# A change to a kernel

A Trainium2 kernel in raw Bass. Each change is traced through the code before it is run; then its result is given, and at the end why.

## The inputs

The reference program's inputs, by name, type and shape:

~~~text
L0_attn_x: float32 [1, 4096, 256]
L0_attn_W_in: float32 [4384, 256]
L0_attn_b_in: float32 [4384]
L0_attn_conv_w: float32 [2304, 4]
L0_attn_dt_bias: float32 [32]
L0_attn_A_log: float32 [32]
L0_attn_D: float32 [32]
L0_attn_norm_w: float32 [2048]
L0_attn_W_out: float32 [256, 2048]
L0_attn_b_out: float32 [256]
L0_ffn_w_gate: float32 [16, 256]
L0_ffn_w1_e: float32 [16, 128, 256]
L0_ffn_w3_e: float32 [16, 128, 256]
L0_ffn_w2_e: float32 [16, 256, 128]
L0_ffn_w1_s: float32 [256, 256]
L0_ffn_w3_s: float32 [256, 256]
L0_ffn_w2_s: float32 [256, 256]
L1_attn_Wq: float32 [256, 256]
L1_attn_gq: float32 [256]
L1_attn_bq: float32 [256]
L1_attn_Wk: float32 [256, 256]
L1_attn_gk: float32 [256]
L1_attn_bk: float32 [256]
L1_attn_Wv: float32 [256, 256]
L1_attn_gv: float32 [256]
L1_attn_bv: float32 [256]
L1_attn_Wp: float32 [256, 256]
L1_attn_bp: float32 [256]
L1_ffn_Wg: float32 [8, 256]
L1_ffn_W1: float32 [8, 512, 256]
L1_ffn_W2: float32 [8, 512, 256]
L1_ffn_W3: float32 [8, 256, 512]
~~~

## The kernel

This version passes the check below. Parts that the changes do not touch are left out, as marked.

~~~python
import numpy as np
import concourse.bass as bass
from concourse import mybir
from contextlib import ExitStack
F32 = mybir.dt.float32
I32 = mybir.dt.int32
ALU = mybir.AluOpType
ACT = mybir.ActivationFunctionType
AX = mybir.AxisListType
ds = bass.ds
P = 128
S, D = 4096, 256
# ... lines 13 to 18 left out
H, HP, N = 32, 64, 128
INTER = H * HP
CH = INTER // P
CC = CH + 2
TAPS = 4
TB = 2
BLK = TB * P
NB = S // BLK
NQ = 4
HQ = H // NQ
CQ = CH // NQ
GW = HQ * HP
STEPS = TB * NQ
# ... lines 32 to 35 left out
E0, K0, F0, GR0, TG0 = 16, 4, 128, 4, 2
# ... lines 37 to 56 left out
    def inside(self, total):
        return 0 <= self.n < total
# ... lines 59 to 62 left out
def pipeline(total, drain, body):
    for n in range(total + drain):
        body(Step(n))
def reached(eng, sem, step, ring=0, per=1):
    at = step.back(ring)
    if at.n >= 0:
        eng.wait_ge(sem, at.n * per + per)
def landed(eng, sems, step, ring=0):
    at = step.back(ring)
# ... lines 72 to 75 left out
        self.eng, self.sem, self.count = eng, sem, 0
# ... lines 77 to 80 left out
def bcast(ap, n):
    return ap.unsqueeze(2).to_broadcast([ap.shape[0], ap.shape[1], n])
def middle(ap, n):
    return ap.unsqueeze(1).to_broadcast([ap.shape[0], n, ap.shape[1]])
# ... lines 85 to 107 left out
def constants(nc, top, sem):
    sb = lambda n, s, d=F32: top.enter_context(nc.sbuf_tensor(n, s, d))
    k = {
        "ident": sb("ident", [P, P]),
        "upto": sb("upto", [P, P]),
        "before": sb("before", [P, P]),
# ... lines 114 to 116 left out
    with nc.Block() as block:
        @block.gpsimd
        def _(pool):
            nc.gpsimd.memset(k["ident"][:], 0.0).then_inc(zeroed, 1)
            nc.gpsimd.memset(k["upto"][:], 1.0).then_inc(zeroed, 1)
# ... lines 122 to 130 left out
class Shared:
    def __init__(self, nc, ctx, sem, xnT, w13s, w2s, sh_dram):
        sb = lambda n, s, d=F32: ctx.enter_context(nc.sbuf_tensor("f_" + n, s, d))
# ... lines 134 to 141 left out
    def up(self, pe, j):
        g, c = divmod(j, 2)
        for bank, off, done, kept in ((self.h1, 0, self.s_up1, self.s_silu), (self.h3, FS, self.s_up3, self.s_kept)):
            if j:
                pe.wait_ge(kept, j)
# ... lines 147 to 187 left out
def norm_phase(nc, sem, tag, k, xs, x_dram, xnT, rows, w_small, small, ns, loads, blank, xn, s_row, bias_dt, u, z, s_weights):
    ctx = ExitStack()
    sb = lambda n, s, d=F32: ctx.enter_context(nc.sbuf_tensor(tag + n, s, d))
    ps = lambda n: ctx.enter_context(nc.psum_tensor(tag + n, [P, GT], F32))
    with ctx:
# ... lines 193 to 204 left out
        with nc.Block() as block:
            @block.sync
            def _(sp):
# ... lines 208 to 211 left out
                def step(s):
# ... lines 213 to 218 left out
            def _(dve):
# ... lines 220 to 234 left out
                def invert(part):
                    at = slice(part * T // PARTS, (part + 1) * T // PARTS)
# ... lines 237 to 240 left out
                def step(s):
# ... lines 242 to 254 left out
                    if q.inside(NG):
                        reached(dve, s_q, q)
                        nc.vector.tensor_copy(small[:, ds(q.n * BIG, BIG), :],
                                              q_ps[:].rearrange("p (t c) -> p t c", t=BIG)[:, :, 0:ns]).then_inc(s_qc, 1)
                pipeline(NG, LATE, step)
            @block.gpsimd
            def _(pool):
# ... lines 262 to 265 left out
                for g in range(NG):
                    at = slice(g * BIG, (g + 1) * BIG)
                    pool.wait_ge(s_qc, g + 1)
                    link(v.tensor_tensor(u[:, at, :], small[:, at, E0:SM0], middle(bias_dt[:, 0, :], BIG), ALU.add))
# ... lines 270 to 272 left out
            def _(act):
                def root(part):
                    at = slice(part * T // PARTS, (part + 1) * T // PARTS)
                    act.wait_ge(s_small, 7 * part + 7)
                    nc.scalar.activation(tmp[:, at], var[:, at], ACT.Sqrt).then_inc(s_std, 1)
                def step(s):
# ... lines 279 to 281 left out
                    if g.inside(NG):
                        reached(act, s_t, g)
                        for c in range(KD):
                            ins = nc.scalar.activation(xnT[:, c, ds(g.n * GT, GT)], t_ps[c][:], ACT.Copy)
# ... lines 286 to 294 left out
                pipeline(NG, 2, step)
            @block.tensor
            def _(pe):
                def step(s):
# ... lines 299 to 307 left out
                    if p.inside(NG):
                        reached(pe, s_pc, p, 1)
                        reached(pe, s_tc, p)
                        for c in range(KD):
                            ins = nc.tensor.matmul(p_ps[:], w_small[:, c, :], xnT[:, c, ds(p.n * GT, GT)],
# ... lines 313 to 322 left out
                pipeline(NG, 3, step)
def ranks(nc, link, dst, src, n, buf):
    v = nc.vector
    for e in range(n):
        one = src[:, :, e:e + 1]
        if e + 1 < n:
            ins = v.tensor_tensor(buf[:, :, e + 1:, e], one.to_broadcast([P, T, n - 1 - e]), src[:, :, e + 1:], ALU.is_ge)
        if e:
            ins = v.tensor_tensor(buf[:, :, :e, e], one.to_broadcast([P, T, e]), src[:, :, :e], ALU.is_gt)
    link(ins)
    link(v.tensor_reduce(dst, buf[:], AX.X, ALU.add))
def route_phase(nc, sem, k, small, posi, pay, etab_i, decay, s_blank, s_row, shared):
    ctx = ExitStack()
    e_n, k_n, nt = E0, K0, NT0
    M = E0 // GR0
    C8 = TG0 * M
    sb = lambda n, s, d=F32: ctx.enter_context(nc.sbuf_tensor("r0_" + n, s, d))
    ps = lambda n: ctx.enter_context(nc.psum_tensor("r0_" + n, [P, GT], F32))
    with ctx, Semaphores(nc, sem) as own:
        sc, sel, wgt, rank, pos, tmp, incl = (sb(n, [P, T, e_n]) for n in ("sc", "sel", "wgt", "rank", "pos", "rtmp", "incl"))
        cmp = sb("cmp", [P, T, C8, C8])
        gs, grank, pair, allowed, cum = (sb(n, [P, T, GR0]) for n in ("gs", "grank", "pair", "gsel", "gcum"))
# ... lines 345 to 347 left out
        row = sb("row", [P, T])
# ... lines 349 to 362 left out
        with nc.Block() as block:
# ... lines 364 to 371 left out
                    nc.tensor.matmul(within[:, 0:W], k["before"][:], flat, start=True, stop=True)
# ... lines 373 to 388 left out
            def _(dve):
# ... lines 390 to 392 left out
                extra["middle"](dve)
                s4 = sc[:].rearrange("p t (g m) -> p t g m", m=M)
                link(v.tensor_tensor(gs[:], s4[:, :, :, 0], s4[:, :, :, 1], ALU.add))
                for a, b in ((0, 2), (0, 3), (1, 2), (1, 3), (2, 3)):
                    link(v.tensor_tensor(pair[:], s4[:, :, :, a], s4[:, :, :, b], ALU.add))
                    link(v.tensor_tensor(gs[:], gs[:], pair[:], ALU.max))
# ... lines 399 to 414 left out
                for j, dst in enumerate((r4, w4)):
# ... lines 416 to 423 left out
                link(v.tensor_reduce(row[:], wgt[:], AX.X, ALU.add))
                link(v.tensor_scalar(row[:], row[:], 1e-6, None, ALU.add))
                link(v.reciprocal(row[:], row[:]))
                link(v.tensor_tensor(wgt[:], wgt[:], bcast(row[:], e_n), ALU.mult))
# ... lines 428 to 441 left out
                link(v.scalar_tensor_tensor(pos[:], middle(base[:], T), float(P), pos[:], ALU.mult, ALU.add))
# ... lines 443 to 450 left out
                link(v.tensor_tensor(ecmp[:], middle(endt[:], JC), bcast(jf[:], e_n), ALU.is_le))
                link(v.tensor_reduce(ef[:], ecmp[:], AX.X, ALU.add))
                link(v.tensor_scalar(etab_i[:], ef[:], float(e_n - 1), None, ALU.min))
def decay_work(nc, ctx, sem, k, small, u, z, a_log, dt, tabs, acum_dram, eacum_dram, w_out, norm_col, s_sh, big,
               within, totals, side):
    sb = lambda n, s, d=F32: ctx.enter_context(nc.sbuf_tensor(n, s, d))
    ps = lambda n: ctx.enter_context(nc.psum_tensor(n, [P, GT], F32))
    e = sb("dt_e", [P, T, H])
    z2 = small[:].rearrange("p t c -> p (t c)")[:, 0:T * H].rearrange("p (t h) -> p t h", h=H)
    acc = e
    ea = sb("exp_a", [P, H])
# ... lines 462 to 466 left out
    s_e, s_adt, s_sum, s_sumk, s_rows, s_rowc, s_exp, s_st, s_k, s_rec, s_rowe = (sem("dt_" + n) for n in (
        "exp", "adt", "sums", "sums_kept", "rows", "rows_kept", "exps", "stored", "diff", "reciprocal", "rows_exped"))
    s_far = sem("dt_far_set")
    s_big = [sem(f"big_weights{n}") for n in range(len(big))]
    cols = T * H // 2
# ... lines 472 to 478 left out
    def middle_of_vector(dve):
# ... lines 480 to 493 left out
        link(v.scalar_tensor_tensor(u[:], dt[:], -1.0, middle(ea[:], T), ALU.mult, ALU.mult))
        dve.sem_inc(s_adt, 1)
    def vector(dve):
        dve.wait_ge(s_sumk, 2)
        nc.vector.tensor_tensor(tabs[:, :, 1, :], tabs[:, :, 2, :], tabs[:, :, 0, :], ALU.add).then_inc(s_k, 1)
    def scalar(act, scores):
        a = nc.scalar.activation
        a(e[:], z[:], ACT.Exp).then_inc(s_e, 1)
        a(ea[:], a_log[:], ACT.Exp).then_inc(s_e, 1)
        scores()
        for j in range(UPS):
            if j == SUMS:
                for n in range(2):
                    act.wait_ge(s_sum, n + 1)
                    a(half(tabs[:, :, 0, :], n), sum_ps[:].rearrange("p (t h) -> p t h", h=H), ACT.Copy, scale=-1.0)
                    a(half(tabs[:, :, 2, :], n), tot_ps[:].rearrange("p (t h) -> p t h", h=H), ACT.Copy).then_inc(s_sumk, 1)
# ... lines 510 to 512 left out
                a(rowsE, rowsT, ACT.Exp).then_inc(s_rowe, 1)
# ... lines 514 to 516 left out
            if j == COUNT - 1:
                act.wait_ge(s_big[0], 16)
                for c in range(CH):
                    a(w_out[:, c, :], w_out[:, c, :], ACT.Copy, scale=norm_col[:, c:c + 1])
        side.keep_down(act, UPS // 2 - 1)
        act.wait_ge(s_k, 1)
        a(tabs[:, :, 1:3, :].rearrange("p t a h -> p t (a h)"),
          tabs[:, :, 1:3, :].rearrange("p t a h -> p t (a h)"), ACT.Exp).then_inc(s_exp, 1)
    def tensor(pe, count):
        flat = u[:].rearrange("p t h -> p (t h)")
        pe.wait_ge(s_sh, 48)
        for j in range(UPS):
            if j == SUMS:
                pe.wait_ge(s_adt, 1)
                for n in range(2):
                    if n:
                        pe.wait_ge(s_sumk, n)
                    nc.tensor.matmul(sum_ps[:], k["upto"][:], flat[:, n * cols:(n + 1) * cols], start=True, stop=True)
                    nc.tensor.matmul(tot_ps[:], k["ones"][:], flat[:, n * cols:(n + 1) * cols], start=True, stop=True).then_inc(s_sum, 1)
                    for g in range(BIG):
                        at = n * BIG + g
                        ins = nc.tensor.matmul(row_ps[n][:, g * P:(g + 1) * P], flat[:, at * P:(at + 1) * P], k["upto"][:],
                                               start=True, stop=True)
                    ins.then_inc(s_rows, 1)
            side.up(pe, j)
# ... lines 542 to 547 left out
    def sync(sp):
# ... lines 549 to 551 left out
        for b in range(1, VB):
            sp.dma_start(acum_dram.rearrange("t q b h l -> (t q) b h l")[:, b, :, 0:b * VW],
                         far[:, :, 0:b * VW].to_broadcast([P, HQ, b * VW])).then_inc(s_st, 16)
# ... lines 555 to 569 left out
    return {"gpsimd": gpsimd, "middle": middle_of_vector, "vector": vector, "scalar": scalar,
            "tensor": tensor, "sync": sync}
class Events:
    def __init__(self, sem, per, base=0):
        self.sem, self.per, self.base = sem, per, base
    def wait(self, eng, i, n):
# ... lines 576 to 588 stand in the diff
    sb = lambda n, s, d=F32: ctx.enter_context(nc.sbuf_tensor("m_" + n, s, d))
    OLD = TAPS - 1
    PW = BLK + OLD
    with ctx:
        cv = sb("cv", [P, 6, BLK])
        hT = sb("hT", [P, CC, BLK])
# ... lines 595 to 604 stand in the diff
        hdd = sb("hdd", [P, 2, GW])
        state = sb("state", [P, INTER])
        sq = sb("sq", [P, 2, CQ, P])
        sqacc = sb("sqacc", [P, TB, CQ, P])
        sqf = sb("sqf", [P, TB, P])
        bsum, wsum = sb("bsum", [P, CC]), sb("wsum", [P, OLD, CC])
        early = sb("early", [P, OLD, CC])
        mo = sb("mo", [P, TB, D])
        xrow = sb("xrow", [P, TB, K0, RW])
        bank = lambda n: ctx.enter_context(nc.psum_tensor("m_" + n, [P, GT], F32))
        hp, gp, up, tr, out_ps = [bank("hp0"), bank("hp1")], bank("gp"), bank("up"), bank("tr"), bank("out")
# ... lines 616 to 619 left out
        hproj, heva, tapped = ev("h_projected", CC), ev("h_kept", CC), ev("tapped", CC * OLD)
        silued = ev("silued", CC // 2)
        gproj, gkept = ev("g_projected", CH), ev("g_kept", CH)
        turned, turn_kept = ev("turned", CC), ev("turn_kept", CC)
        ta_done, tb_done, c_copied = ev("sums_copied", 1), ev("decays_copied", 1), ev("c_copied", 1)
        exped, mixed, scaled = ev("exped", STEPS), ev("mixed", STEPS), ev("c_scaled", STEPS)
        off, upd, diag = ev("off_done", STEPS), ev("update_done", STEPS), ev("diag_done", STEPS)
        y3d, gated = ev("y3_done", STEPS), ev("gated", STEPS)
        grown, hddd, aged = ev("state_grown", STEPS), ev("hdd_done", STEPS), ev("state_aged", STEPS)
        squared, summed = ev("squared", STEPS), ev("squares_summed", STEPS - TB)
        outd, mok = ev("out_done", STEPS), ev("mo_kept", 1)
        ss_done, ss_kept, folded = ev("ss_done", 1), ev("ss_kept", 1), ev("squares_folded", 2 * TB)
        s_ar = [sem(f"m_rows_loaded{n}") for n in range(4)]
        s_er = [sem(f"m_decay_rows_loaded{n}") for n in range(TB)]
# ... lines 634 to 638 left out
        rows_e = eacum_dram.rearrange("t h l -> t (h l)")
        def fresh(q):
            first = [0, 1] if q == 0 else []
            own = [conv_of(q * CQ + c) for c in range(CQ)]
            soon = first + own[:2]
            return soon + [None] * (4 - len(soon)), own[2:]
        with nc.Block() as block:
            @block.sync
            def _(sp):
                def token_rows(i, t):
                    if i:
                        sp.wait_ge(s_scat[t], i * (K0 * 16))
                    row = tokens(rows, i * TB + t)
                    sp.dma_start(xrow[:, t, :, 0:D], row.to_broadcast([P, K0, D])).then_inc(s_row[t], 16)
                    sp.dma_start(xrow[:, t, :, D:RW].bitcast(I32), pay[:, i * TB + t]).then_inc(s_row[t], 16)
                def row_matrix(n):
                    if n >= NB * STEPS:
                        return
                    i, s = divmod(n, STEPS)
                    q, t = divmod(s, TB)
                    diag.wait(sp, i, s - 3)
                    for b in range(VB):
# ... lines 661 to 668 stand in the diff
                        token_rows(0, 0)
                    if q == 1:
                        token_rows(i, 1)
                    if q == NQ - 1 and i + 1 < NB:
                        token_rows(i + 1, 0)
                    if i == 0 and q == 0:
                        row_matrix(0)
                        row_matrix(1)
                        sp.dma_start(etab_dram.rearrange("(c p) -> p c", p=P), etab_i[:], allow_slow_non_contiguous=True).then_inc(s_et, 16)
# ... lines 678 to 690 stand in the diff
                sp.wait_ge(s_mo, NB * 16 + 16)
            @block.gpsimd
            def _(pool):
                g = nc.gpsimd
                g.memset(state[:], 0.0).then_inc(s_init, 1)
                pool.wait_ge(s_init, 1)
                def scale(i, q, t):
                    s = q * TB + t
                    pool.wait_ge(s_er[t], (i * NQ + q) * 16 + 16)
                    c_copied.wait(pool, i, 1)
                    g.tensor_tensor(er[:, t], er[:, t], middle(cT[:, t * P:(t + 1) * P], HQ), ALU.mult).then_inc(scaled.sem, 1)
                def weigh(i, q, t):
                    s = q * TB + t
                    turn_kept.wait(pool, i, 2 + (q + 1) * CQ)
                    tb_done.wait(pool, i, 1)
# ... lines 706 to 718 stand in the diff
                        return
                    squared.wait(pool, i, s + 1)
                    summed.wait(pool, i, s - 3)
                    g.tensor_tensor(sqacc[:, t], sqacc[:, t], sq[:, s % 2], ALU.add).then_inc(summed.sem, 1)
                def fold_squares(i, t):
                    summed.wait(pool, i, STEPS - 2 * TB + t + 1)
                    half = sqacc[:, t, 0:CQ // 2]
                    g.tensor_tensor(half, half, sqacc[:, t, CQ // 2:CQ], ALU.add).then_inc(folded.sem, 1)
# ... lines 727 to 758 stand in the diff
            @block.scalar
            def _(act):
                a = nc.scalar.activation
                act.wait_ge(s_bias, 1)
                def first_tap(i, n):
                    c = chunk_of(n)
                    hproj.wait(act, i, n + 1)
                    silued.wait(act, i, n // 2 - 2)
                    a(cv[:, n % 6, :], hp[n % 2][:, OLD:PW], ACT.Identity, bias=bsum[:, c:c + 1],
                      scale=conv[:, c, OLD:TAPS]).then_inc(heva.sem, 1)
                def silu(i, q, pair):
                    n = pair * 2
                    tapped.wait(act, i, (n + 2) * OLD)
                    if pair:
                        y3d.wait(act, i, (q + 1) * TB - STEPS)
                    else:
                        turned.wait(act, i, 2 - CC)
                        c_copied.wait(act, i, 0)
                    a(hT[:, n:n + 2, :], cv[:, n % 6:n % 6 + 2, :], ACT.Silu).then_inc(silued.sem, 1)
                def gate(i, q, c):
                    gproj.wait(act, i, q * CQ + c + 1)
                    outd.wait(act, i, (q - 1) * TB)
                    squared.wait(act, i, (q - 1) * TB)
                    cc = q * CQ + c
                    a(gT[:, q % 2 * CQ + c, :], gp[:, 0:BLK], ACT.Silu, bias=bias[:, cc:cc + 1]).then_inc(gkept.sem, 1)
                def square(i, q, t):
                    s = q * TB + t
                    gated.wait(act, i, s + 1)
                    src = gT[:, q % 2 * CQ:(q % 2 + 1) * CQ, t * P:(t + 1) * P]
                    if q:
# ... lines 789 to 795 stand in the diff
                    if heads[0] == 0:
                        act.wait_ge(s_ar[s % 4], (i * 2 + s // 4 + 1) * 16 * VB)
# ... lines 798 to 808 stand in the diff
                        silu(*u, u[1] * 2 + 1)
                    for c in range(CQ):
                        if u:
                            gate(*u, c)
                            if c == 0:
# ... lines 814 to 837 stand in the diff
            @block.vector
            def _(dve):
                v_ = nc.vector
                link = Chain(dve, s_dve)
                b, w_ = bias[:, CH:CH + CC], lambda j: conv[:, :, j]
                link(v_.tensor_tensor(wsum[:, 0, :], w_(0), w_(1), ALU.add))
                link(v_.tensor_tensor(wsum[:, 1, :], wsum[:, 0, :], w_(2), ALU.add))
                link(v_.tensor_tensor(wsum[:, 2, :], wsum[:, 1, :], w_(3), ALU.add))
                link(v_.tensor_tensor(early[:, 0, :], b, wsum[:, 1, :], ALU.mult))
                link(v_.tensor_tensor(early[:, 1, :], b, wsum[:, 0, :], ALU.mult))
                link(v_.tensor_tensor(early[:, 2, :], b, w_(0), ALU.mult))
                link(v_.tensor_tensor(bsum[:], b, wsum[:, 2, :], ALU.mult))
                dve.sem_inc(s_bias, 1)
                def taps(i, n):
# ... lines 852 to 854 left out
                    if i == 0:
                        fix = v_.tensor_tensor(o[:, 0:OLD], o[:, 0:OLD], early[:, :, c], ALU.subtract)
                        link(fix)
                    for j in range(OLD):
                        if j:
                            tapped.wait(dve, i, n * OLD + j)
                        v_.scalar_tensor_tensor(o, hp[n % 2][:, j:j + BLK], conv[:, c, j:j + 1], o,
                                                ALU.mult, ALU.add).then_inc(tapped.sem, 1)
                def mix(i, q, t):
# ... lines 864 to 870 stand in the diff
                    turned.wait(dve, i, cc + 3)
                    diag.wait(dve, i, (q - 1) * TB)
                    hddd.wait(dve, i, (q - 1) * TB)
                    v_.tensor_tensor(hdt[:, q % 2, :, c * P:(c + 1) * P].rearrange("p t (h d) -> p t h d", d=HP),
                                     tr[:, 0:BLK].rearrange("p (t h d) -> p t h d", t=TB, d=HP),
                                     dt[:, ds(i * TB, TB), 2 * cc:2 * cc + 2].unsqueeze(3)
                                     .to_broadcast([P, TB, 2, HP]), ALU.mult).then_inc(turn_kept.sem, 1)
                def grow(i, q, t):
                    s = q * TB + t
                    upd.wait(dve, i, s + 1)
                    aged.wait(dve, i, s + 1)
                    cols = slice(q * GW, (q + 1) * GW)
                    v_.tensor_tensor(state[:, cols], state[:, cols], up[:], ALU.add).then_inc(grown.sem, 1)
                def finish(i, q, t):
                    s = q * TB + t
                    diag.wait(dve, i, s + 1)
                    gated.wait(dve, i, s)
                    for c in range(CQ):
                        cc, cols = q * CQ + c, slice(c * P, (c + 1) * P)
                        ins = v_.scalar_tensor_tensor(y1[:, cols], hT[:, conv_of(cc), t * P:(t + 1) * P],
                                                      d_col[:, cc:cc + 1], yt[s % 2][:, cols], ALU.mult, ALU.add)
                    ins.then_inc(y3d.sem, 1)
                    y3d.wait(dve, i, s + 1)
# ... lines 894 to 921 stand in the diff
                        if soon[c] is not None:
# ... lines 923 to 936 stand in the diff
                mm = nc.tensor.matmul
                def project(i, n):
                    tapped.wait(pe, i, (n - 1) * OLD)
                    col = (CH + chunk_of(n)) * P
                    for kd in range(KD):
                        ins = mm(hp[n % 2][:, 0:PW], w_proj[:, kd, col:col + P], xpad[:, kd, ds(i * BLK, PW)],
                                 start=kd == 0, stop=kd == KD - 1)
                    ins.then_inc(hproj.sem, 1)
                def project_gate(i, q, c):
                    cc = q * CQ + c
                    gkept.wait(pe, i, cc)
                    for kd in range(KD):
                        ins = mm(gp[:, 0:BLK], w_proj[:, kd, cc * P:(cc + 1) * P], xpad[:, kd, ds(i * BLK + OLD, BLK)],
                                 start=kd == 0, stop=kd == KD - 1)
                    ins.then_inc(gproj.sem, 1)
                def turn(i, n):
                    turn_kept.wait(pe, i, n)
                    silued.wait(pe, i, n // 2 + 1 if n >= 2 else 1)
                    for t in range(TB):
                        rows = slice(t * P, (t + 1) * P)
                        if n == 0:
                            ins = mm(tr[:, rows], hT[:, 0, rows], hT[:, 1, rows], start=True, stop=True)
                        else:
                            ins = nc.tensor.transpose(tr[:, rows], hT[:, 0 if n == 1 else n, rows], k["ident"][:])
                    ins.then_inc(turned.sem, 1)
# ... lines 962 to 968 stand in the diff
                        half = slice(h % 2 * HP, (h % 2 + 1) * HP)
                        ins = mm(yt[s % 2][half, c * P:(c + 1) * P], state[:, hc:hc + HP], er[:, t, h, :],
                                 start=h < 2, stop=False, skip_group_check=True)
                    ins.then_inc(off.sem, 1)
                def update(i, q, t):
# ... lines 974 to 980 stand in the diff
                    turn_kept.wait(pe, i, 2 + (q + 1) * CQ)
                    for h in range(HQ):
                        c = h // 2
                        half = slice(h % 2 * HP, (h % 2 + 1) * HP)
                        ins = mm(yt[s % 2][half, c * P:(c + 1) * P], hdt[:, q % 2, t, h * HP:(h + 1) * HP], ar[:, s % 4, h, :],
                                 start=False, stop=True, skip_group_check=True)
                    ins.then_inc(diag.sem, 1)
                def project_out(i, q, t):
                    s = q * TB + t
                    gated.wait(pe, i, s + 1)
                    if s == 0:
                        mok.wait(pe, i, 0)
                    for c in range(CQ):
                        cc = q * CQ + c
                        ins = mm(out_ps[:, t * D:(t + 1) * D], gT[:, q % 2 * CQ + c, t * P:(t + 1) * P], w_out[:, cc, :],
                                 start=s == 0 and c == 0, stop=cc == CH - 1, skip_group_check=True)
# ... lines 997 to 1009 stand in the diff
                        if u:
                            project_gate(*u, c)
                            if u[1] == 0 and c == 0:
# ... lines 1013 to 1040 stand in the diff
        self.up, self.down, self.nu, self.nd, self.up_at, self.down_at = up, down, nu, nd, up_at, down_at
    def load(self, q, e, s):
        q.dma_start(self.up_at(e), self.up[:, :, e * self.nu:(e + 1) * self.nu]).then_inc(s, 16)
        q.dma_start(self.down_at(e, 0, self.nd), self.down[:, e * self.nd:(e + 1) * self.nd]).then_inc(s, 16)
def sorted_phase(nc, sem, tag, k, by_slot, etab, experts, e_n, f, nt, y_dram, s_yg, beside):
    ctx = ExitStack()
    sb = lambda n, s, d=F32: ctx.enter_context(nc.sbuf_tensor(tag + n, s, d))
    ps = lambda n, w=GT: ctx.enter_context(nc.psum_tensor(tag + n, [P, w], F32))
    FC = f // P
    with ctx:
# ... lines 1051 to 1072 left out
        with nc.Block() as block:
# ... lines 1074 to 1113 left out
            def _(act):
# ... lines 1115 to 1119 left out
                def step(s):
# ... lines 1121 to 1132 left out
                pipeline(nt, 3, step)
            @block.vector
            def _(dve):
                v = nc.vector
                def step(s):
# ... lines 1138 to 1156 left out
                pipeline(nt, 3, step)
            @block.tensor
            def _(pe):
                held = {}
                def expert(s):
                    if s.n not in held:
                        held[s.n] = pe.value_load(etab[0:1, ds(s.n, 1)], min_val=0, max_val=e_n - 1)
                    return held[s.n]
                def step(s):
# ... lines 1166 to 1199 left out
                pipeline(nt, 3, step)
def turned_phase(nc, sem, tag, k, rows, lists, etab, experts, e_n, f, nt, y_dram, xnT, s_first, ahead):
    ctx = ExitStack()
    sb = lambda n, s, d=F32: ctx.enter_context(nc.sbuf_tensor(tag + n, s, d))
# ... lines 1204 to 1206 left out
    with ctx:
# ... lines 1208 to 1226 left out
        def reader(eng):
            numbers = {}
            def number(s):
                if s.inside(nt) and s.n not in numbers:
                    numbers[s.n] = eng.value_load(etab[0:1, ds(s.n, 1)], min_val=0, max_val=e_n - 1)
                return numbers.get(s.n)
            return number
        with nc.Block() as block:
# ... lines 1235 to 1264 left out
            def _(act):
                number = reader(act)
                def step(s):
# ... lines 1268 to 1279 left out
                    if c.inside(nt) and c.n % 2 == 0:
                        reached(act, s_dn, c)
                        landed(act, s_y, c, YR)
                        nc.scalar.activation(y[:, c.slot(YR), :], d_ps[0][:, 0:D], ACT.Copy, scale=gate_of(c.n)).then_inc(s_yk[0], 1)
                pipeline(nt, 3, step)
            @block.vector
            def _(dve):
                v = nc.vector
                number = reader(dve)
                def step(s):
# ... lines 1290 to 1309 left out
                pipeline(nt, 3, step)
            @block.tensor
            def _(pe):
                number = reader(pe)
                def step(s):
# ... lines 1315 to 1344 left out
                pipeline(nt, 3, step)
class Join:
    def __init__(self, nc, ctx, sem, xs, x_dram, mo_dram, sh_dram, ss, b_out, w_small, loads, s_w1, room, yg):
        sb = lambda n, s, d=F32: ctx.enter_context(nc.sbuf_tensor("j_" + n, s, d))
# ... lines 1349 to 1357 left out
    def sync(self, sp):
        for g in range(NG):
# ... lines 1360 to 1366 left out
            for dst, src in list(zip(at, self.drams))[0:3 if g < SHARED_EARLY else 2]:
                sp.dma_start(dst, tokens(src, g * BIG, BIG)).then_inc(self.s_in[g % 2], 16)
# ... lines 1369 to 1380 left out
    def add_bias(self, pool, n):
        g, rest = divmod(n - self.FIRST + 4, 11)
# ... lines 1383 to 1385 left out
        self.nc.gpsimd.tensor_tensor(self.sr[:, g % 2], self.sr[:, g % 2], middle(self.b_out[:], BIG), ALU.add).then_inc(self.s_b, 1)
    def tile(self, dve, n):
        g, at = divmod(n - self.FIRST, 11)
# ... lines 1389 to 1410 left out
def bridge_phase(nc, sem, k, xs, y_dram, xnT, rows, w_small, w_qkv, w_p, bn_g, bn_b, bp, lists, etab, etab_dram, out, s_out, w13s, w2s, arena, s_yg, experts, ahead):
    ctx = ExitStack()
    sb = lambda n, s, d=F32: ctx.enter_context(nc.sbuf_tensor("b_" + n, s, d))
# ... lines 1414 to 1419 left out
    with ctx:
# ... lines 1421 to 1439 left out
        row = sb("row", [P, T])
# ... lines 1441 to 1457 left out
        bank = [ctx.enter_context(nc.psum_tensor(f"b_bank{n}", [P, GT], F32)) for n in range(8)]
# ... lines 1459 to 1498 left out
        with nc.Block() as block:
# ... lines 1500 to 1561 left out
            def _(pe):
                mm = nc.tensor.matmul
# ... lines 1564 to 1588 left out
                def step(s):
# ... lines 1590 to 1621 left out
                for n in AFTER[:18]:
                    if n == AFTER[4]:
# ... lines 1624 to 1626 left out
                        mm(totals[:, 0:W], k["ones"][:], flat, start=True, stop=True).then_inc(s_pre, 1)
# ... lines 1628 to 1673 left out
            def _(act):
# ... lines 1675 to 1682 left out
                def step(s):
# ... lines 1684 to 1711 left out
                for n in AFTER[:16]:
                    if n == AFTER[5]:
                        act.wait_ge(s_e, 1)
                        ac(wgt[:], rt[:], ACT.Exp).then_inc(s_ex, 1)
# ... lines 1716 to 1756 left out
            def _(dve):
# ... lines 1758 to 1778 left out
                def unit(n):
                    g, r = row_of(n)
                    dve.wait_ge(s_kept, n + 1)
                    v.bn_stats(stats[:, r, ds(g, 1), :].rearrange("p a s -> p (a s)"), plane(r, g)).then_inc(s_st, 1)
                def step(s):
# ... lines 1784 to 1871 left out
                def load(m):
# ... lines 1873 to 1886 left out
                    v.tensor_tensor(half(0), half(0), wide(bcast(token_f[:, at], k_n)), ALU.mult).then_inc(s_load, 1)
                def moments(a, b, upto):
                    dve.wait_ge(s_st, upto)
# ... lines 1890 to 1913 left out
                def add_bias(g):
                    part = xs[:, g * BIG:(g + 1) * BIG, :]
                    v.tensor_tensor(part, part, middle(bp[:], BIG), ALU.add).then_inc(s_bp, 1)
# ... lines 1917 to 1963 left out
def program(nc, x, w_proj, b_proj, b_dt, conv_w, dt_bias, a_log, d_col, norm_col, w_out, b_out,
# ... lines 1965 to 1972 left out
    row = lambda ap: ap.partition_broadcast(P)
    with ExitStack() as top:
        sem = lambda n: top.enter_context(nc.semaphore(n))
        sb0 = lambda ctx: (lambda n, s, d=F32: ctx.enter_context(nc.sbuf_tensor(n, s, d)))
        k = constants(nc, top, sem)
        sb = sb0(top)
# ... lines 1979 to 1988 left out
        with ExitStack() as ssd:
            sb = sb0(ssd)
            dt = sb("dt", [P, T, H])
            tabs = sb("tabs", [P, T, 3, H])
            wpj, wo = sb("wpj", [P, KD, (CH + CC) * P]), sb("wo", [P, CH, D])
            bias, conv, dcol, ncol = sb("bias", [P, CH + CC]), sb("conv", [P, CC, TAPS]), sb("dcol", [P, CH]), sb("ncol", [P, CH])
# ... lines 1995 to 2077 left out
def layout(i):
# ... lines 2079 to 2083 left out
    up = lambda w, v: np.concatenate([w, v], axis=1)
# ... lines 2085 to 2114 left out
~~~

## The check

Each version is built for the chip and then run in the instruction-level simulator with its race detector on. The run must end, and the outputs must be finite and agree with the reference within bounds. A version can fail by a data race, a semaphore race, a deadlock, NaN or inf, wrong values, a read of memory that it has not written, or a refusal by the build. The simulator fills memory that was never written with NaN and refuses most reads of bytes that still belong to an earlier tile.

## Change 1, to the kernel above

~~~diff
--- before.py
+++ after.py
@@ -576,13 +576,25 @@
         value = i * self.per + n + self.base
         if value > 0:
             eng.wait_ge(self.sem, value)
-DEPTH = 2
+DEPTH = 3
 def slots(body):
     for n in range(NB * NQ + DEPTH):
         def at(lag):
             i, q = divmod(n - lag, NQ)
             return (i, q) if 0 <= i < NB else None
-        body(at(0), at(1), at(2))
+        body(n, at(0), at(1))
+def older(m):
+    return divmod(m - 1, NQ) + (1,) if 0 < m <= NB * NQ else None
+def newer(m):
+    return divmod(m, NQ) + (0,) if 0 <= m < NB * NQ else None
+def pair(m):
+    return [s for s in (older(m), newer(m)) if s]
+def kept(i, t):
+    return 1 + i % 2 if t else 0
+def both(i):
+    return slice(0, 2 + i % 2, 1 + i % 2)
+def last_of(step):
+    return step is not None and step[1] == NQ - 1 and step[2] == TB - 1
 def ssd_phase(nc, sem, k, xpad, w_proj, w_out, bias, conv, d_col, dt, tabs, acum_dram, eacum_dram, ss, mo_dram,
               rows, posi, pay, by_slot, etab_i, etab_dram, etab):
     ctx = ExitStack()
@@ -595,10 +607,10 @@
         cT = sb("cT", [P, BLK])
         gT = sb("gT", [P, 2 * CQ, BLK])
         hdt = sb("hdt", [P, 2, TB, GW])
-        btok = sb("btok", [P, TB, N])
-        ta = sb("ta", [P, TB, H])
-        tb = sb("tb", [P, TB, 2, H])
-        gm = sb("gm", [P, TB, P])
+        btok = sb("btok", [P, TB + 1, N])
+        ta = sb("ta", [P, TB + 1, H])
+        tb = sb("tb", [P, TB + 1, 2, H])
+        gm = sb("gm", [P, TB + 1, P])
         ar = sb("ar", [P, 4, HQ, P])
         er = sb("er", [P, TB, HQ, P])
         y1 = sb("y1", [P, GW])
@@ -661,8 +673,16 @@
                         src = acum_dram[ds(i * TB + t, 1), q, b].rearrange("a h l -> (a h l)")
                         sp.dma_start(ar[b * VW:(b + 1) * VW, s % 4].rearrange("p h l -> p (h l)"),
                                      src.partition_broadcast(VW)).then_inc(s_ar[s % 4], 16)
-                def body(w, u, v):
+                def decay_rows(i, q, t):
+                    s = q * TB + t
+                    off.wait(sp, i, s - 1)
+                    src = rows_e[ds(i * TB + t, 1), q * HQ * P:(q + 1) * HQ * P]
+                    sp.dma_start(er[:, t].rearrange("p h l -> p (h l)"),
+                                 src.rearrange("a n -> (a n)").partition_broadcast(P)).then_inc(s_er[t], 16)
+                def body(n, w, u):
                     if not w:
+                        for i, q, t in pair(n):
+                            decay_rows(i, q, t)
                         return
                     i, q = w
                     if i == 0 and q == 0:
@@ -678,13 +698,9 @@
                     if i == 1 and q == 0:
                         sp.wait_ge(s_et, 16)
                         sp.dma_start(etab[:], etab_dram[0:NT0].unsqueeze(0)).then_inc(s_et, 16)
-                    for t in range(TB):
-                        s = q * TB + t
-                        off.wait(sp, i, s - 1)
-                        src = rows_e[ds(i * TB + t, 1), q * HQ * P:(q + 1) * HQ * P]
-                        sp.dma_start(er[:, t].rearrange("p h l -> p (h l)"),
-                                     src.rearrange("a n -> (a n)").partition_broadcast(P)).then_inc(s_er[t], 16)
-                        row_matrix(i * STEPS + s + TB)
+                    for i, q, t in pair(n):
+                        decay_rows(i, q, t)
+                        row_matrix(i * STEPS + q * TB + t + TB)
                 sp.sem_inc(s_mo, 16)
                 slots(body)
                 sp.wait_ge(s_et, 32)
@@ -706,13 +722,13 @@
                     upd.wait(pool, i, s - 1)
                     g.tensor_tensor(hdd[:, s % 2].rearrange("p (h c) -> p h c", c=HP),
                                     hdt[:, q % 2, t].rearrange("p (h c) -> p h c", c=HP),
-                                    bcast(tb[:, t, 0, q * HQ:(q + 1) * HQ], HP), ALU.mult).then_inc(hddd.sem, 1)
+                                    bcast(tb[:, kept(i, t), 0, q * HQ:(q + 1) * HQ], HP), ALU.mult).then_inc(hddd.sem, 1)
                 def age(i, q, t):
                     s = q * TB + t
                     off.wait(pool, i, s + 1)
-                    grown.wait(pool, i, s)
+                    grown.wait(pool, i, s if t else s + TB - STEPS)
                     sv = state[:, q * GW:(q + 1) * GW].rearrange("p (h c) -> p h c", c=HP)
-                    g.tensor_tensor(sv, sv, bcast(tb[:, t, 1, q * HQ:(q + 1) * HQ], HP), ALU.mult).then_inc(aged.sem, 1)
+                    g.tensor_tensor(sv, sv, bcast(tb[:, kept(i, t), 1, q * HQ:(q + 1) * HQ], HP), ALU.mult).then_inc(aged.sem, 1)
                 def add_squares(i, q, t):
                     s = q * TB + t
                     if q == 0:
@@ -727,32 +743,37 @@
                     folded.wait(pool, i, 2 * t + 1)
                     ss_done.wait(pool, i, 0)
                     g.tensor_tensor(sqf[:, t], sqacc[:, t, 0], sqacc[:, t, 1], ALU.add).then_inc(folded.sem, 1)
-                def body(w, u, v):
+                def body(n, w, u):
                     if w:
                         i, q = w
-                        for n in range(q * TB, q * TB + TB):
-                            t, r = divmod(n, K0)
+                        for m in range(q * TB, q * TB + TB):
+                            t, r = divmod(m, K0)
                             if r == 0:
                                 pool.wait_ge(s_row[t], i * 32 + 32)
                             pool.indirect_dma_start(by_slot, bass.IndirectOffsetOnAxis(posi[:, i * TB + t, r:r + 1], 0),
                                                     xrow[:, t, r, :], None).then_inc(s_scat[t], 16)
+                    a, b, last = older(n - 1), newer(n - 1), newer(n - 2)
+                    if b:
+                        mixed.wait(pool, b[0], b[1] * TB + 1)
+                        scale(*b)
+                    if last:
+                        add_squares(*last)
+                    if a:
+                        weigh(*a)
+                    if b:
+                        weigh(*b)
+                    if a:
+                        age(*a)
+                    if b:
+                        age(*b)
+                    if last and last[1] == NQ - 1:
+                        fold_squares(last[0], 0)
                     if u:
-                        i, q = u
-                        mixed.wait(pool, i, q * TB + TB)
-                        scale(i, q, 0)
-                        weigh(i, q, 0)
-                        weigh(i, q, 1)
-                        age(i, q, 0)
-                        scale(i, q, 1)
-                    if v:
-                        add_squares(*v, 1)
-                        if v[1] == NQ - 1:
-                            fold_squares(v[0], 1)
-                    if u:
-                        age(i, q, 1)
-                        add_squares(i, q, 0)
-                        if q == NQ - 1:
-                            fold_squares(i, 0)
+                        scale(*u, 1)
+                    if a:
+                        add_squares(*a)
+                        if last_of(a):
+                            fold_squares(a[0], 1)
                 slots(body)
                 for t in range(TB):
                     pool.wait_ge(s_scat[t], NB * K0 * 16)
@@ -789,7 +810,7 @@
                         summed.wait(act, i, s - 3)
                         a(sq[:, s % 2], src, ACT.Square).then_inc(squared.sem, 1)
                     else:
-                        folded.wait(act, i, 0)
+                        folded.wait(act, i, (t + 1 - TB) * 2)
                         a(sqacc[:, t], src, ACT.Square).then_inc(squared.sem, 1)
                 def exps(i, q, t, heads):
                     s = q * TB + t
@@ -798,11 +819,12 @@
                         ta_done.wait(act, i, 1)
                     for h in heads:
                         row = ar[:, s % 4, h, :]
-                        ins = a(row, row, ACT.Exp, bias=ta[:, t, q * HQ + h:q * HQ + h + 1])
+                        ins = a(row, row, ACT.Exp, bias=ta[:, kept(i, t), q * HQ + h:q * HQ + h + 1])
                     if heads[-1] == HQ - 1:
                         ins.then_inc(exped.sem, 1)
-                def body(w, u, v):
-                    soon, late = fresh(w[1]) if w else ([None] * 4, [])
+                def body(n, w, u):
+                    soon, late = fresh(w[1]) if w else ([None] * 4, [None] * 2)
+                    last = newer(n - 2)
                     if u:
                         if u[1] == 0:
                             silu(*u, 0)
@@ -814,24 +836,28 @@
                                 silu(*u, u[1] * 2 + 2)
                         if soon[c] is not None:
                             first_tap(w[0], soon[c])
-                        if c == 1 and v:
-                            square(*v, 1)
-                    for t, lead in enumerate((1, 2)):
-                        if w:
-                            exps(*w, t, range(0, lead))
-                            first_tap(w[0], late[t])
-                            exps(*w, t, range(lead, HQ))
-                    if v and v[1] == NQ - 1:
-                        i = v[0]
+                        if c == 1 and last:
+                            square(*last)
+                    for step, chunk in ((older(n), 0), (newer(n), 1)):
+                        lead = chunk + 1
+                        if step:
+                            exps(*step, range(0, lead))
+                        if late[chunk] is not None:
+                            first_tap(w[0], late[chunk])
+                        if step:
+                            exps(*step, range(lead, HQ))
+                    step = older(n - 1)
+                    if last_of(step):
+                        i = step[0]
                         outd.wait(act, i, STEPS)
                         act.wait_ge(s_mo, i * 16 + 16)
                         a(mo[:].rearrange("p t d -> p (t d)"), out_ps[:], ACT.Copy).then_inc(mok.sem, 1)
                         mok.wait(act, i, 1)
                         act.dma_start(tokens(mo_dram, i * TB, TB), mo[:]).then_inc(s_mo, 16)
-                    if u:
-                        square(*u, 0)
-                    if v and v[1] == NQ - 1:
-                        i = v[0]
+                    if step:
+                        square(*step)
+                    if last_of(older(n - 2)):
+                        i = older(n - 2)[0]
                         ss_done.wait(act, i, 1)
                         a(ss[:, ds(i * TB, TB)], tr[:, BLK:BLK + TB], ACT.Copy).then_inc(ss_kept.sem, 1)
                 slots(body)
@@ -864,7 +890,7 @@
                     s = q * TB + t
                     exped.wait(dve, i, s + 1)
                     turn_kept.wait(dve, i, 1)
-                    v_.scalar_tensor_tensor(ar[:, s % 4], ar[:, s % 4], 3.0e38, middle(gm[:, t, :], HQ),
+                    v_.scalar_tensor_tensor(ar[:, s % 4], ar[:, s % 4], 3.0e38, middle(gm[:, kept(i, t), :], HQ),
                                             ALU.min, ALU.mult).then_inc(mixed.sem, 1)
                 def keep(i, q, c):
                     cc = q * CQ + c
@@ -894,28 +920,31 @@
                     gkept.wait(dve, i, (q + 1) * CQ)
                     gg = gT[:, q % 2 * CQ:(q % 2 + 1) * CQ, t * P:(t + 1) * P]
                     v_.tensor_tensor(gg, gg, y1[:].rearrange("p (c l) -> p c l", l=P), ALU.mult).then_inc(gated.sem, 1)
-                def body(w, u, v):
-                    soon, late = fresh(w[1]) if w else ([None] * 4, [])
+                def body(n, w, u):
+                    soon, late = fresh(w[1]) if w else ([None] * 4, [None] * 2)
+                    a, b = older(n - 1), newer(n - 1)
                     if w and w[1] == 0:
-                        exped.wait(dve, w[0], 0)
-                        v_.tensor_copy(ta[:], tabs[:, ds(w[0] * TB, TB), 0, :]).then_inc(ta_done.sem, 1)
+                        i = w[0]
+                        exped.wait(dve, i, -1)
+                        v_.tensor_copy(ta[:, both(i)], tabs[:, ds(i * TB, TB), 0, :]).then_inc(ta_done.sem, 1)
                     if u and u[1] == 0:
                         i = u[0]
                         silued.wait(dve, i, 1)
+                        hddd.wait(dve, i, -1)
+                        aged.wait(dve, i, -1)
+                        v_.tensor_copy(tb[:, both(i)], tabs[:, ds(i * TB, TB), 1:3, :]).then_inc(tb_done.sem, 1)
+                        src = tr[:, 0:BLK].rearrange("p (t c) -> p t c", t=TB)
+                        turned.wait(dve, i, 1)
+                        v_.tensor_tensor(gm[:, both(i)], src, middle(k["upto"][:], TB), ALU.mult).then_inc(turn_kept.sem, 1)
+                        turned.wait(dve, i, 2)
+                        upd.wait(dve, i, -1)
+                        v_.tensor_copy(btok[:, both(i)], src).then_inc(turn_kept.sem, 1)
                         scaled.wait(dve, i, 0)
                         v_.tensor_copy(cT[:], hT[:, 1, :]).then_inc(c_copied.sem, 1)
-                        hddd.wait(dve, i, 0)
-                        aged.wait(dve, i, 0)
-                        v_.tensor_copy(tb[:], tabs[:, ds(i * TB, TB), 1:3, :]).then_inc(tb_done.sem, 1)
-                        src = tr[:, 0:BLK].rearrange("p (t c) -> p t c", t=TB)
-                        turned.wait(dve, i, 1)
-                        v_.tensor_tensor(gm[:], src, middle(k["upto"][:], TB), ALU.mult).then_inc(turn_kept.sem, 1)
-                        turned.wait(dve, i, 2)
-                        upd.wait(dve, i, 0)
-                        v_.tensor_copy(btok[:], src).then_inc(turn_kept.sem, 1)
-                    if u:
-                        mix(*u, 0)
-                        mix(*u, 1)
+                    if a:
+                        mix(*a)
+                    if b:
+                        mix(*b)
                     for c in range(CQ):
                         if u:
                             keep(*u, c)
@@ -923,14 +952,14 @@
                             taps(w[0], soon[c])
                     if w:
                         taps(w[0], late[0])
-                    if u:
-                        grow(*u, 0)
-                        finish(*u, 0)
+                    if a:
+                        finish(*a)
+                        grow(*a)
                     if w:
                         taps(w[0], late[1])
-                    if u:
-                        finish(*u, 1)
-                        grow(*u, 1)
+                    if b:
+                        finish(*b)
+                        grow(*b)
                 slots(body)
             @block.tensor
             def _(pe):
@@ -962,7 +991,7 @@
                 def from_state(i, q, t):
                     s = q * TB + t
                     scaled.wait(pe, i, s + 1)
-                    grown.wait(pe, i, s)
+                    grown.wait(pe, i, s if t else s + TB - STEPS)
                     y3d.wait(pe, i, s - 1)
                     for h in range(HQ):
                         hc, c = (q * HQ + h) * HP, h // 2
@@ -974,7 +1003,7 @@
                     s = q * TB + t
                     hddd.wait(pe, i, s + 1)
                     grown.wait(pe, i, s)
-                    mm(up[:], btok[:, t, :], hdd[:, s % 2], start=True, stop=True).then_inc(upd.sem, 1)
+                    mm(up[:], btok[:, kept(i, t), :], hdd[:, s % 2], start=True, stop=True).then_inc(upd.sem, 1)
                 def inside(i, q, t):
                     s = q * TB + t
                     mixed.wait(pe, i, s + 1)
@@ -997,13 +1026,14 @@
                     ins.then_inc(outd.sem, 1)
                 def add_up(i):
                     folded.wait(pe, i, 2 * TB)
-                    turn_kept.wait(pe, i + 1 if i + 1 < NB else i, 2 + CQ if i + 1 < NB else CC)
+                    turn_kept.wait(pe, i + 1 if i + 1 < NB else i, 2 + 2 * CQ if i + 1 < NB else CC)
                     ss_kept.wait(pe, i, 0)
                     for t in range(TB):
                         ins = mm(tr[:, BLK + t:BLK + t + 1], sqf[:, t, :], k["ones"][:, 0:1], start=True, stop=True)
                     ins.then_inc(ss_done.sem, 1)
-                def body(w, u, v):
-                    soon, late = fresh(w[1]) if w else ([None] * 4, [])
+                def body(n, w, u):
+                    soon, late = fresh(w[1]) if w else ([None] * 4, [None] * 2)
+                    a, b, last = older(n - 1), newer(n - 1), newer(n - 2)
                     if u and u[1] == 0:
                         turn(u[0], 0)
                     for c in range(CQ):
@@ -1013,28 +1043,27 @@
                                 turn(u[0], 1)
                         if soon[c] is not None:
                             project(w[0], soon[c])
+                        if c == 2 and last:
+                            project_out(*last)
                         if u:
-                            if u[1] == 1 and c == 0:
+                            if u[1] == 2 and c == 0:
                                 ss_kept.wait(pe, u[0], 0)
                             turn(u[0], 2 + u[1] * CQ + c)
                     if w:
                         project(w[0], late[0])
-                    if u:
-                        from_state(*u, 0)
-                        inside(*u, 0)
-                        update(*u, 0)
+                    for step in pair(n - 1):
+                        from_state(*step)
+                        inside(*step)
+                    if a:
+                        update(*a)
                     if w:
                         project(w[0], late[1])
-                    if v:
-                        project_out(*v, 1)
-                    if u:
-                        from_state(*u, 1)
-                        inside(*u, 1)
-                        update(*u, 1)
-                    if v and v[1] == NQ - 1:
-                        add_up(v[0])
-                    if u:
-                        project_out(*u, 0)
+                    if a:
+                        project_out(*a)
+                    if b:
+                        update(*b)
+                    if last_of(older(n - 2)):
+                        add_up(older(n - 2)[0])
                 slots(body)
 class Experts:
     def __init__(self, up, down, nu, nd, up_at, down_at):
~~~

### Trace

1. Hunks in order.
 - `DEPTH = 3`, `body(n, at(0), at(1))`; new helpers `older`, `newer`, `pair`, `kept`, `both`, `last_of`.
 - `btok`, `ta`, `tb`, `gm` grow from TB to TB+1 entries.
 - SP: `decay_rows` iterates over `pair(n)`, also when `w` is None; `er`, `ar`, `s_er`, `s_ar`.
 - Pool: `tb` index by `kept`; `age` has a new `grown` count; the body is reordered.
 - ACT: `folded` count, `ta` index, exps over `older(n)`, `newer(n)`; squares, `mo` and `ss` copies move.
 - DVE: tables written through `both(i)` with counts of -1; mix, finish and grow over a, b.
 - PE: `grown` count, `btok` index, `add_up` count, order of the body.

2. Steps. NB=16, NQ=4, TB=2, STEPS=8, so slots run n=0..66. `pair(m)` is (m-1, t=1), then (m, t=0). In slot n: u=n-1, a=(n-2,1), b=(n-1,0), last=(n-2,0). Across slots the steps go s=0; 1,2; 3,4; ... in order, so every counter indexed by s still counts in order. Ends: `older(0)` and `newer(-1)` are None; n=64 has u=63, a=(62,1), b=(63,0); n=65 has a=(63,1), b None, last=(63,0); at n=66 `older(64)`=(15,3,1), so `add_up` and the `ss` copy still run. All 128 steps occur once.

3. Tables. Block i uses entry 0 for t=0 and 1+i%2 for t=1; `both(0)` is 0:2 and `both(1)` is 0:3:2, entries 0 and 2. Shapes stay two entries wide. Can DVE overwrite an entry still read? For `ta`, `exped.wait(dve, i, -1)` is 8i-1, which covers (i-1,3,0), the last reader of entry 0. Step (i-1,3,1) reads the other odd entry; block i-2's reads are long counted. `tb` waits for both `hddd` and `aged` at -1, `btok` for `upd` at -1: the same arithmetic. `gm` is read only by DVE's own earlier mixes, which `turned.wait(dve, i, 1)` covers through PE's `mixed` waits in `inside`, and mix a then reads the other entry. All four close on the alternating entry.

4. Are new entries written before they are read? Mix waits `turn_kept.wait(dve, i, 1)`, update waits for `turn_kept` at 2+(q+1)*CQ, weigh waits `tb_done`, exps waits `ta_done`. Written extents are exactly the entries `kept` selects. The operands keep their dtype and partitions; only a free step changes. Growth is 256+128+256+512 = 1152 bytes per partition, and the total cannot be formed from printed lines.

5. `er` and scale. SP slot n loads (n-1,1) after off of (n-2,1), and (n,0) after off of (n-1,0); both offs are in PE slot n. Pool slot n scales (n-1,0), loaded in SP slot n-1, and its last scale is `scale(*u, 1)`, step (n-1,1), loaded in SP slot n. PE needs `scaled` for a, from pool slot n-1, and for b, early in pool slot n. Is there a cycle? Pool's last scale needs off(a); PE's off(a) needs scale from slot n-1. None arises. `cT` is rewritten after `scaled.wait(dve, i, 0)`; the last scale of block i-1 is in the preceding slot.

6. `ar`. `row_matrix(s+2)` runs in SP slot n-1 for the rows that ACT exponentiates in slot n: step (n-2,1) gives row (n-1,1), step (n-1,0) gives row (n,0). Slot 0 issues rows 0, 1, 2; slot 1 issues 3, 4. Row r waits for diag through r-4, so the ring of four holds. Row 128 from (63,0) returns; slot 64 has no row call and loads only the decay rows of (63,1). Mix in slot n uses exps from slot n-1.

7. State. `from_state` and `age` at t=0 wait grown s+TB-STEPS, e.g. block 1, q=2: 8+4+2-8=6, which counts (0,2,1) at s=5, the last writer of those columns. At t=1 they wait s, counting (q,0). For block 0 at t=0 the value is not positive: who orders PE after the memset? Pool waits `s_init` before any scale, and PE waits `scaled`. Closed. While grow or age works on a, b touches other columns.

8. PE slot n: off/diag a, off/diag b, `update(*a)`, late project, `project_out(*a)`, `update(*b)`. `update(*a)` needs hddd(a). Pool has weigh a, weigh b, age a, age b; weigh b needs u's keeps, which DVE does before finish a and which depend on PE turns earlier in the slot. Grow a needs upd(a) and aged(a); update b waits grown through a, so `up` has one owner. DVE's taps of late[1] come after grow a, and PE's project late[1] comes after update a: same order, no cycle.
 `yt[s%2]`: y3d s-1 names step s-2, finished in slot n-1 for both a and b. `hdd[s%2]`: upd s-1, also slot n-1. `hdt[q%2]`: keep of Q=n-1 waits diag and hddd through (n-3,1), slot n-1.

9. `gT` and `out_ps`. Gate of Q=n-1 waits outd and squared through (n-3,1), both in slot n-1. `project_out(*last)` at c==2 needs finish of (n-2,0), end of DVE slot n-1. In `out_ps` s=0 alone starts; per the Trainium skill's PSUM page a start clears bits over the whole bank, so t=1 must follow s=0 and finds its bits clear: PE issues (0,0), then (0,1). ACT copies after outd=8(i+1); s=0 of the next block waits `mok`, made in the preceding ACT slot. That keeps PE and ACT apart in the bank.

10. Squares. ACT does (n-2,0) at c==1 and (n-2,1) late; pool adds in the same order. At q=0 the counts are 4i-2 and 4i: fold t=0 then t=1 give two each, so each `sqacc` half is folded first. Summed for s=6, 7 are counts 5, 6, as fold waits. The folds are in slot Q+2, `add_up` in Q+3; the next fold waits `ss_done`.

11. The `tr` bank, where the PSUM page makes any overlap of two engines an error. `add_up(i)` runs in slot 4i+6, whose u is (i+1, q=1). It waits turn_kept 2+2*CQ=10, all keeps through q=1, so DVE is out of the bank. PE's next turn is at q=2, c=0, behind `ss_kept.wait(pe, u[0], 0)` = i+1, which ACT satisfies at the end of slot 4i+6. For i=15 it waits CC. The moved count and the moved `u[1] == 2` agree.

12. ACT tail of a slot: the `mo` copy waits outd of a, which needs finish a, which needs taps late[0]; both first taps precede it on ACT. No cycle. Names: `a` stays the activation in ACT's body; the shadowing `a`, `b` in the others are local to body. Redefinition of the helper names in left-out lines cannot be seen.

13. Weighing: no fault has been found. The riskiest access is DVE rewriting table entries while step (i-1,3,1) still reads its own; the -1 waits with `return slice(0, 2 + i % 2, 1 + i % 2)` close it. The leftover risks are the stepped slice in the builder, 1152 bytes of space, and unseen lines. The forecast is that the version passes.

Verdict before the run: it passes the check (chance of passing: 85 in 100).

### Result

The version passed the check. It also gave the right result on a Trainium2 chip.

## Why change 1 passed

A near version failed with a data race:

~~~text
RaceCondition: Single-core race (core 0)
WRITE(m_ta) without proper synchronization with prior op READ(m_ta) which is Activation instruction #183, but this WRITE is only synchronized with Activation instructions through #182.
Prior Instruction I-4602 : ACT Activation out=[dt.float32@m_ar_set+2304:[[4096, 128], [1, 128]]] in=[dt.float32@m_ar_set+2304:[[4096, 128], [1, 128]], dt.float32@m_ta_set+26:[[96, 128], [1, 1]], 1, 0] func=ActivationFunctionType.Exp 
Current Instruction I-8789 : DVE TensorCopy out=[dt.float32@m_ta_set:[[96, 128], [64, 2], [1, 32]]] in=[dt.float32@tabs_set+192:[[3072, 128], [96, 2], [1, 32]]]  update:S[m_sums_copied]++1
~~~

From that version to this one:

~~~diff
--- before.py
+++ after.py
@@ -926,11 +926,11 @@
                     if w and w[1] == 0:
                         i = w[0]
-                        exped.wait(dve, i - 1, 0)
+                        exped.wait(dve, i, -1)
                         v_.tensor_copy(ta[:, both(i)], tabs[:, ds(i * TB, TB), 0, :]).then_inc(ta_done.sem, 1)
                     if u and u[1] == 0:
                         i = u[0]
                         silued.wait(dve, i, 1)
-                        hddd.wait(dve, i - 1, 0)
-                        aged.wait(dve, i - 1, 0)
+                        hddd.wait(dve, i, -1)
+                        aged.wait(dve, i, -1)
                         v_.tensor_copy(tb[:, both(i)], tabs[:, ds(i * TB, TB), 1:3, :]).then_inc(tb_done.sem, 1)
                         src = tr[:, 0:BLK].rearrange("p (t c) -> p t c", t=TB)
@@ -938,5 +938,5 @@
                         v_.tensor_tensor(gm[:, both(i)], src, middle(k["upto"][:], TB), ALU.mult).then_inc(turn_kept.sem, 1)
                         turned.wait(dve, i, 2)
-                        upd.wait(dve, i - 1, 0)
+                        upd.wait(dve, i, -1)
                         v_.tensor_copy(btok[:, both(i)], src).then_inc(turn_kept.sem, 1)
                         scaled.wait(dve, i, 0)
~~~

The riskiest access is DVE's copy into `ta` for the next block, while ACT still reads the old table. `kept` puts t=0 in entry 0 every block and t=1 in entry 1 or 2 by parity. So `ta[:, both(i)]` overwrites entry 0, last read by step (i-1, 3, 0), and the t=1 entry of block i-2; step (i-1, 3, 1) reads the other one. `exped.wait(dve, i, -1)` gives 8i-1, which counts the last head of step (i-1, 3, 0).

The near version's `exped.wait(dve, i - 1, 0)` gives 8(i-1). Its message fits i=1: the source offset 192 is TB·96, and the stepped output `[64, 2]` writes entries 0 and 2. The value is then 0, and `if value > 0` emits no wait. The read at `m_ta_set+26` is entry 0, column 3·8+2: step (0, 3, 0), head 2. ACT issues heads 2 to 7 after the late tap, so DVE's synchronisation through #182 is likely that `first_tap`. The present wait is for 7, the seventh `exped`, made by that step.

The `hddd`, `aged` and `upd` waits changed alike, guarding `tb` and `btok`; the message names only `ta`. The rule is in the code: with no barrier between, another engine's rewrite needs a count covering the entry's last reader.

The trace in hindsight. The forecast was right. Step 3 decided it: it found `ta` entry 0, its last reader (i-1, 3, 0) and the count 8i-1, which is the access the near version lost.

Step 4 is false in "256+128+256+512 = 1152 bytes": `btok` adds N=128 floats, 512 bytes, so the sum is 512+128+256+512 = 1408. Step 13 repeats "1152 bytes". Step 4 is also false in "update waits for `turn_kept` at 2+(q+1)*CQ": that wait stands in `inside` and in `weigh`. `update` itself waits for `hddd` and `grown`; `weigh` makes `hddd` after its own `turn_kept` wait, and PE issues `inside` of a step before its `update`, so `btok` is still written first. The verdict depended on neither slip.

The pass settles step 13's doubts about the stepped slice, the space and the unseen lines, and step 12's about helper names redefined in left-out lines. Step 8's cycle argument did not print how `taps` waits for ACT.

To carry over. When a table gains an alternating entry but one entry is still shared by every block, work out in numbers the count that the rewrite waits for, and check that it includes the shared entry's last reader, above all for the first rewrite, where a low count may emit no wait.
